# A change to a kernel

A Trainium2 kernel in raw Bass. Each change is traced through the code before it is run; then its result is given, and at the end why.

## The inputs

From the reference program:

~~~python
kernel_name = 'mk_seq_postln_d1_jaxref_r8_44db34'
~~~

The reference program's inputs, by name, type and shape:

~~~text
L0_attn_hidden_states: float32 [2, 1024, 512]
L0_attn_up_w: float32 [128, 512]
L0_attn_gate_w: float32 [128, 512]
L0_attn_local_point: float32 [128]
L0_attn_local_approx_output: float32 [512, 128]
L0_attn_fuse_weight: float32 [512, 128, 6]
L0_attn_discount_factor: float32 [6]
L0_attn_ffn_gate_w: float32 [1248, 512]
L0_attn_ffn_up_w: float32 [1248, 512]
L0_attn_ffn_down_w: float32 [512, 1248]
L0_ffn_c1_w: float32 [16, 512]
L0_ffn_c2_w: float32 [1792, 16]
L0_ffn_w1: float32 [1792, 512]
L0_ffn_w2t: float32 [1792, 512]
~~~

## The kernel

This version passes the check below. Parts that the changes do not touch are left out, as marked.

~~~python
from contextlib import ExitStack, contextmanager
import concourse.bass as bass
from concourse import mybir
F32 = mybir.dt.float32
F16 = mybir.dt.float16
BF16 = mybir.dt.bfloat16
I32 = mybir.dt.int32
U8 = mybir.dt.uint8
ALU = mybir.AluOpType
ACT = mybir.ActivationFunctionType
AX = mybir.AxisListType
ABSMAX = bass.bass_isa.ReduceOp.absmax
P = 128
TOKENS, H, S, G = 2048, 512, 128, 6
F1, F2, RANK, SPARSITY = 1248, 1792, 16, 32
THD, EPS = 2.5, 1e-5
KC = H // P
GT = 512
GROUPS = TOKENS // GT
# ... lines 20 to 22 left out
U1, U2 = C1 // 2, C2 // 2
# ... lines 24 to 36 left out
TERMS = G + 1
RING = 3
XT_AT = W2_AT
FUSE_AT = XT_AT + 2 * KC * GT
# ... lines 41 to 45 left out
HID_SCALE = 2.0 ** -17
CONST_COLS = 4 + SPARSITY + P
MAX_ORDER = [("x", 0), ("t", 0), ("x", 1), ("c1", 0), ("t", 1), ("x", 2), ("t", 2), ("x", 3), ("t", 3), ("w", 0), ("w", 2)]
LOWER = 2.0 ** 34
class Steps:
    def __init__(self, engine, sem):
        self.engine, self.sem, self.base, self.n = engine, sem, 0, 0
    def did(self, instruction):
        instruction.then_inc(self.sem, 1)
        self.n += 1
    def settle(self):
        self.engine.wait_ge(self.sem, self.base + self.n)
    @contextmanager
    def loop(self, start, end, per):
        base, n = self.base, self.n
        with self.engine.Fori(start, end) as i:
# ... lines 62 to 65 left out
def program(nc, x, x_t, ug_t, point, discount, fuse_t, w1_all, c1_rep, c2_rep, w2_all, consts, out):
    ctx = ExitStack()
    with ctx:
        def sb(name, shape, dt):
            return ctx.enter_context(nc.sbuf_tensor(name, shape, dt))
        def sem(name):
            return ctx.enter_context(nc.semaphore(name))
# ... lines 73 to 85 left out
        disc_sb = sb("disc_sb", [P, G], F32)
        sc = sb("sc", [P, 64], F32)
        small = sb("small", [P, 44], F32)
        z_later, z_last, c2_later, c2_last = [const_sb[:, i:i + 1] for i in range(4)]
        rev32 = const_sb[:, 4:4 + SPARSITY]
        ident32 = const_sb[:, 4 + SPARSITY:4 + SPARSITY + P]
        x_part, x_all = sc[:, 0:4], sc[:, 4:8]
        w_part, w_all = sc[:, 8:12], sc[:, 12:16]
        x_exp, x_scale, x_inv = sc[:, 16:20], sc[:, 20:24], sc[:, 24:28]
        w_max, w_exp, w_scale, w_inv = sc[:, 28:30], sc[:, 30:32], sc[:, 32:34], sc[:, 34:36]
        gate_out, up_out, down_out = sc[:, 36:40], sc[:, 40:44], sc[:, 44:48]
        w1_part_max = sc[:, 36:42]
        spare, hid_out = sc[:, 48:52], sc[:, 52:53]
        factor = sc[:, 53:53 + G]
        c1_part, c1_all, c1_exp, c1_scale, c1_inv = [sc[:, i:i + 1] for i in range(59, 64)]
        stats = small[:, 0:24].rearrange("p (t s) -> p t s", t=TPG)
        mv = small[:, 24:32].rearrange("p (t s) -> p t s", t=TPG)
        ve, y, ya = small[:, 32:36], small[:, 36:40], small[:, 40:44]
        t_part, t_all = small[:, 0:4], small[:, 4:8]
# ... lines 105 to 111 stand in the diff
        fuse_raw = [words(FUSE_AT + (m + 1) * H, H) for m in range(TERMS)]
        ug = words(UG_AT, KC * 2 * S)
        def fuse_part(m, part):
            at = 2 * (FUSE_AT + m * H) + part * H
            return big16[:, at:at + H]
        def term_part(m, part, a=0, n=GT):
            at = 2 * (TERM_AT + m * GT) + part * GT + a
            return big16[:, at:at + n]
        term = [work32[:, i * GT:(i + 1) * GT] for i in range(RING)]
        delta, keep, delta_keep = [work32[:, (RING + i) * GT:(RING + i + 1) * GT] for i in range(3)]
        w1_raw = words(W1_AT - W1_SLOT, C1 * W1_SLOT)
        w2_raw = words(W2_AT + W2_SHIFT, C2 * W2_SLOT)
        def w1_part(s, k, part):
            at = 2 * W1_AT + k * 2 * H + part * H
            return lambda a, n: big16[:, bass.ds(s * (2 * W1_SLOT) + (at + a), n)]
        def w2_part(c, k, part):
            at = 2 * W2_AT + k * 2 * H + part * H
            return lambda a, n: big16[:, bass.ds(c * (2 * W2_SLOT) + (at + a), n)]
        def x_part16(g, part, kc, a=0, n=GT):
# ... lines 131 to 136 left out
        c2_raw = spare_x(GROUPS - 2, 0, 2 * F2).bitcast(F32)
        c1_raw = spare_x(GROUPS - 1, 0, 2 * KC * P).bitcast(F32)
        c2_round = spare_x(GROUPS - 1, 2 * KC * P, F2).bitcast(BF16)
# ... lines 140 to 150 left out
        assert a32 + H + 1248 + P // 2 <= W1_AT
        mask_at = 2 * (W1_AT + 5 * W1_SLOT)
        mask = big16[:, mask_at:mask_at + TPG * 2 * P].bitcast(BF16)
        def bank(name):
            return ctx.enter_context(nc.psum_tensor(name, [P, 512], F32))
        pa, pb, pick_a, pick_b = bank("pa"), bank("pb"), bank("pick_a"), bank("pick_b")
        acc = [bank(f"acc{t}") for t in range(TPG)]
        pick_bank = [pick_a, pick_b]
        fuse_in = [sem(f"fuse_in{i}") for i in range(3)]
        vectors_in, small_in, c2_in = sem("vectors_in"), sem("small_in"), sem("c2_in")
        first_in = [sem(f"first_in{kc}") for kc in range(KC)]
        xt_in = [sem("xt_in0"), sem("xt_in1")]
        rows_in = [sem(f"rows_in{g}") for g in range(GROUPS)]
        w1_in = [sem("w1_in0"), sem("w1_in1")]
        w2_in = [sem("w2_in0"), sem("w2_in1")]
        out_done = sem("out_done")
        u_ready, delta_pre_ready, taylor_ready = sem("u_ready"), sem("delta_pre_ready"), sem("taylor_ready")
        term_used = sem("term_used")
        gate_ready, up_ready, down_ready = sem("gate_ready"), sem("up_ready"), sem("down_ready")
        x1t_ready, z_ready, score_ready = sem("x1t_ready"), sem("z_ready"), sem("score_ready")
        hid_ready, sparse_ready = sem("hid_ready"), sem("sparse_ready")
        factor_ready, fuse_hi, u_copied, xhi_ready = sem("factor_ready"), sem("fuse_hi"), sem("u_copied"), sem("xhi_ready")
        term_hi, c2_cast = sem("term_hi"), sem("c2_cast")
        silu_ready, act_hi = sem("silu_ready"), sem("act_hi")
# ... lines 175 to 191 stand in the diff
            return TPG * (1 + GROUPS * phase) + TPG * g + (t + 1)
        act_passed, vector_passed, tensor_passed = sem("act_passed"), sem("vector_passed"), sem("tensor_passed")
        FUSE_LOADS = ((0, 2), (2, 4), (4, TERMS))
        def u_bank(g):
            return (pa, pick_a)[g % 2]
        def delta_bank(g):
            return (pb, pick_b)[g % 2]
        def apart(engine, passed):
            engine.sem_inc(passed, 1)
        block = ctx.enter_context(nc.Block())
        @block.sync
        def _(sp):
            for kc in range(KC):
                sp.dma_start(ug[:, kc * 2 * S:(kc + 1) * 2 * S], ug_t[:, kc * 2 * S:(kc + 1) * 2 * S]).then_inc(first_in[kc], 16)
                sp.dma_start(xt[0][:, kc * GT:(kc + 1) * GT], x_t[:, kc, 0:GT]).then_inc(first_in[kc], 16)
            def load_xt(g):
                sp.dma_start(xt[g % 2].rearrange("p (k t) -> p k t", k=KC),
                             x_t[:, :, g * GT:(g + 1) * GT]).then_inc(xt_in[g % 2], 16)
            def load_rows(g):
                sp.dma_start(rows[:, g * TPG:(g + 1) * TPG, :],
                             x[g * GT:(g + 1) * GT, :].rearrange("(t p) m -> p t m", p=P)).then_inc(rows_in[g], 16)
            for dst, src in ((point_sb[:, :], point), (disc_sb[:, :], discount)):
# ... lines 214 to 219 left out
            sp.dma_start(c2_raw, c2_rep).then_inc(c2_in, 16)
# ... lines 221 to 249 left out
        def _(pe):
            def split_product(dst, weights, g, stop=True):
                apart(pe, tensor_passed)
                for kc in range(KC):
                    for wp, xp in ((0, 0), (0, 1), (1, 0)):
                        mm = nc.tensor.matmul(dst[:, :], weights(wp)(kc * P, P), x_part16(g, xp, kc),
                                              start=(kc == 0 and wp == xp), stop=(stop and kc == KC - 1 and wp == 1))
                return mm
            def second_product(pair, j, weights, first, last, done=None, free=None):
                for t in range(TPG):
                    if free is not None:
                        pe.wait_ge(banks_added, free(t))
                    if t == 0 or free is not None:
                        apart(pe, tensor_passed)
                    for ap, wp in ((0, 0), (0, 1), (1, 0)):
                        mm = nc.tensor.matmul(acc[t][:, :], act_part(pair, j, ap, t * P, P), weights(wp)(0, H),
                                              start=(first and ap == wp), stop=(last and ap == 1))
                    if done is not None:
                        mm.then_inc(done, 1)
            ug_v = ug.rearrange("p (k s) -> p k s", k=KC)
            def up_and_delta(g):
                if g:
                    pe.wait_ge(xt_in[g % 2], (g + 1) // 2 * 16)
                if g >= 2:
                    pe.wait_ge(u_copied, g - 1)
                    pe.wait_ge(delta_ready, g - 1)
# ... lines 276 to 282 left out
            def taylor(g):
                for m in range(TERMS):
                    pe.wait_ge(term_lo, g * TERMS + m + 1)
                    if g == 0:
                        pe.wait_ge(fuse_lo, m + 1)
                    for t in range(TPG):
                        if m == 0:
                            pe.wait_ge(banks_added, g * TPG + t + 1)
                        for tp, fp in ((0, 0), (0, 1), (1, 0)):
                            mm = nc.tensor.matmul(acc[t][:, :], term_part(m, tp, t * P, P), fuse_part(m, fp),
                                                  start=(m == 0 and tp == fp), stop=(m == G and tp == 1))
                        if m == G:
                            mm.then_inc(taylor_ready, 1)
                    if m < G:
# ... lines 297 to 323 left out
            def unit1(g, u, tile=None, start=False):
                for j in range(2):
# ... lines 326 to 330 left out
                    if tile is not None:
# ... lines 332 to 337 left out
                    if tile is not None:
# ... lines 339 to 341 left out
            def down(g, u, kind, tile=None):
                before = g * U1 + u - 1
                for j in range(2):
# ... lines 345 to 351 left out
                    if tile is not None:
# ... lines 353 to 356 left out
            def group1(g):
# ... lines 358 to 361 left out
                with pe.Fori(2, U1) as u:
# ... lines 363 to 366 left out
            pe.wait_ge(delta_ready, GROUPS)
            for u in range(U1):
# ... lines 369 to 375 left out
            pe.wait_ge(c2_stacked, 1)
# ... lines 377 to 379 left out
            with pe.Fori(1, GROUPS - 1) as g:
# ... lines 381 to 384 left out
            def second2(g, u, kind, after_first):
                before = g * U2 + u - 1
                for j in range(2):
# ... lines 388 to 390 left out
                    second_product(before + GROUPS * U1, j, lambda part: w2_part(c, 1, part), first, last,
# ... lines 392 to 404 left out
            def unit2(g, u, after_first, after_hidden, after_third, kind, start=False, by_tile=False):
                for j, dst in enumerate((pa, pb)):
# ... lines 407 to 409 left out
                    hidden(dst, u * 2 + j, g, g * U2 + u, j)
                    (after_first, after_hidden)[j]()
                if kind == "phase 1":
                    before = GROUPS * U1 - 1
# ... lines 414 to 439 left out
            with pe.Fori(0, 2) as g:
# ... lines 441 to 448 left out
                        unit2(g, 4, s(tile, 3), none, none, "middle")
                        transposes(tile + 1, pick_a, tile * PICKS + (PICKS + 3))
                    else:
                        unit2(g + 1, 0, s(tile, 3), none, none, "last")
            for g in (2, 3):
                unit2(g, 1, none, none, none, "first")
                with pe.Fori(2, U2) as u:
                    unit2(g, u, none, none, none, "middle")
                if g == 2:
                    unit2(3, 0, none, none, none, "last")
            before = GROUPS * U2 - 1
            pe.wait_ge(act_lo, N1 + before * 2 + 2)
            for t in range(TPG):
                for j in range(2):
                    for ap, wp in ((0, 0), (0, 1), (1, 0)):
                        mm = nc.tensor.matmul(acc[t][:, :], act_part(before + GROUPS * U1, j, ap, t * P, P),
                                              w2_part(C2 - 2 + j, 1, wp)(0, H), start=False, stop=(j == 1 and ap == 1))
                mm.then_inc(sparse_ready, 1)
        @block.scalar
# ... lines 468 to 473 stand in the diff
                act.activation(fuse_part(m, 0), fuse_raw[m], ACT.Copy, scale=fuse_scale[:, m:m + 1]).then_inc(fuse_hi, 1)
            def x_hi(g, i):
                act.wait_ge(x_scaled, g + 1)
                act.activation(xs[:, bass.ds(g * (2 * KC * GT), KC * GT)], xt[i], ACT.Copy,
                               scale=x_scale[:, bass.ds(g, 1)]).then_inc(xhi_ready, 1)
            def terms_high(g):
                act.wait_ge(u_ready, g + 1)
                act.wait_ge(term_scaled, g + 1)
                if g:
                    act.wait_ge(term_lo, g * TERMS + 1 - RING)
                act.activation(term[g * TERMS % RING], u_bank(g)[:, :], ACT.Copy, scale=t_in[:, g:g + 1]).then_inc(u_copied, 1)
                for m in range(TERMS):
                    n = g * TERMS + m
                    if m:
                        act.wait_ge(terms_ready, g * G + m)
                    else:
                        act.wait_ge(u_copied, g + 1)
                    if g and m < G:
                        act.wait_ge(term_used, (g - 1) * G + m + 1)
# ... lines 493 to 500 stand in the diff
                for d in range(d0, d1):
                    s = C1 - 1 - d
                    for k in range(3):
                        if d:
                            act.wait_ge(w1_lo, 3 * (d - 1) + k + 1)
# ... lines 506 to 511 stand in the diff
            act.wait_ge(c1_scaled, 1)
# ... lines 513 to 527 stand in the diff
                    n = g * C1 + u * 2 + j
                    act.wait_ge(gate_ready, n + 1)
                    if not start:
                        act.wait_ge(act_lo, n - 1)
                    apart(act, act_passed)
                    act.activation(act32[j], pa[:, :], ACT.Silu, scale=gate_out[:, bass.ds(g, 1)]).then_inc(silu_ready, 1)
                    if weights is not None and j == 1:
                        w2_high(weights + W2_FIRST - 1, weights + W2_FIRST)
                    act.wait_ge(swiglu_ready, n + 1)
                    apart(act, act_passed)
                    act.activation(act_part(pair, j, 0), act32[j], ACT.Copy).then_inc(act_hi, 1)
                    if weights is not None and j == 0:
                        w2_high(weights, weights + W2_FIRST - 1)
                    if tile is not None:
                        if j == 0:
                            x1_high(tile)
                        else:
                            x1t_copy(g - 1, u - 1, pick_a)
                if weights is not None:
                    w2_high(weights + W2_FIRST, W2_UNIT if weights == 0 else C2)
            def x1_high(tile):
                act.wait_ge(x1_ready, tile + 1)
                apart(act, act_passed)
                act.activation(x1_part[0], rows[:, bass.ds(tile, 1), :].rearrange("p a m -> p (a m)"), ACT.Copy,
                               scale=X1_SCALE).then_inc(x1_hi, 1)
            def x1t_copy(g, t, src):
                act.wait_ge(x1t_ready, g * TPG + (t + 1))
                apart(act, act_passed)
                dst = xs[:, bass.ds(g * (2 * KC * GT), 2 * KC * GT)].rearrange("p (k t) -> p k t", k=2 * KC)
                act.activation(dst[:, :, bass.ds(t * P, P)], src[:, :].bitcast(F16).rearrange("p (k t) -> p k t", k=2 * KC),
                               ACT.Copy).then_inc(x1t_copied, 1)
            def w2_high(c0, c1):
                act.wait_ge(w_scaled, 2)
                with act.Fori(c0, c1) as c:
                    for k in range(2):
                        act.wait_ge(w2_lo, c * 2 + (k + 1))
                        apart(act, act_passed)
# ... lines 565 to 573 stand in the diff
            act.wait_ge(w2_lo, 2 * C2 + 4)
            with act.Fori(1, GROUPS - 1) as g:
                with act.Fori(1, U1) as u:
                    swiglu(g, u, tile=g * TPG + u - (TPG + 1))
                swiglu(g + 1, 0)
            with act.Fori(1, U1) as u:
                swiglu(GROUPS - 1, u, tile=u + (GROUPS - 1) * TPG - (TPG + 1))
            def hidden(g, u, t=None):
                for j in range(2):
                    n = g * C2 + u * 2 + j
                    act.wait_ge(hid_ready, n + 1)
                    act.wait_ge(act_lo, N1 + n - 1)
                    apart(act, act_passed)
                    act.activation(act32[j], (pa, pb)[j][:, :], ACT.Relu, scale=HID_SCALE)
                    act.activation(act_part(GROUPS * U1 + g * U2 + u, j, 0), (pa, pb)[j][:, :], ACT.Relu,
                                   scale=HID_SCALE).then_inc(act_hi, 1)
                if t is not None:
                    x1_high(t + (GROUPS - 1) * TPG)
                    x1t_copy(GROUPS - 1, t, pick_a)
            with act.Fori(0, 2) as g:
                hidden(g, 0)
                for i in range(2):
                    hidden(g, 3 * i + 1, g * 2 + i)
                    hidden(g, 3 * i + 2)
                    hidden(g, 3 * i + 3)
            with act.Fori(2, GROUPS) as g:
                with act.Fori(0, U2) as u:
                    hidden(g, u)
        @block.gpsimd
        def _(pool):
            def reduce_max(i):
                what, col = MAX_ORDER[i]
                part, whole = {"x": (x_part, x_all), "t": (t_part, t_all), "w": (w_part, w_all), "c1": (c1_part, c1_all)}[what]
                pool.wait_ge(max_part, i + 1)
                nc.gpsimd.partition_all_reduce(whole[:, col:col + 1], part[:, col:col + 1], P, ABSMAX).then_inc(max_ready, 1)
# ... lines 609 to 628 stand in the diff
        def _(dve):
            v = nc.vector
            steps = Steps(dve, vstep)
            step, settle = steps.did, steps.settle
            dve.sem_inc(banks_added, TPG)
            dve.sem_inc(score_used, PICKS)
            dve.sem_inc(w2_lo, 4)
            def power_scales(m, e, s, inv, signal):
                m, e, s, inv = (a.bitcast(I32) for a in (m, e, s, inv))
                step(v.tensor_scalar(e, m, 0x7F800000, None, ALU.bitwise_and))
                settle()
                step(v.tensor_scalar(e, e, float((127 - 40) << 23), float((127 + 40) << 23), ALU.max, ALU.min))
                settle()
                step(v.tensor_scalar(inv, e, float(-(TOP << 23)), None, ALU.add))
                v.tensor_scalar(s, e, -1.0, float((254 + TOP) << 23), ALU.mult, ALU.add).then_inc(signal, 1)
            def take_tile(tile, t, scalar):
                r = rows[:, bass.ds(tile, 1), :].rearrange("p a m -> p (a m)")
                v.scalar_tensor_tensor(out=r, in0=acc[t][:, :], scalar=scalar, in1=r,
                                       op0=ALU.mult, op1=ALU.add).then_inc(banks_added, 1)
# ... lines 648 to 651 left out
            def rest_c2():
                dve.wait_ge(c2_cast, 1)
                v.scalar_tensor_tensor(out=c2_raw, in0=c2_round, scalar=c2_later, in1=c2_raw,
                                       op0=ALU.mult, op1=ALU.add).then_inc(c2_rest, 1)
            def stack_c2():
                dve.wait_ge(c2_cast, 2)
                v.scalar_tensor_tensor(out=c2_stack[:, :], in0=c2_round, scalar=c2_last, in1=c2_raw,
                                       op0=ALU.mult, op1=ALU.add).then_inc(c2_stacked, 1)
            def w1_max(i):
                dve.wait_ge(w1_in[i // 3], 16)
                at = (i // 3 * 5 + i % 3 * 2) * W1_SLOT
                n = (1 if i % 3 == 2 else 2) * W1_SLOT
                step(v.tensor_reduce(w1_part_max[:, i:i + 1], w1_raw[:, at:at + n], axis=AX.X, op=ALU.max,
                                     apply_absolute_value=True))
            def w1_low(d0, d1):
                for d in range(d0, d1):
                    s = C1 - 1 - d
                    for k in range(3):
                        dve.wait_ge(w1_hi, 3 * d + k + 1)
                        v.scalar_tensor_tensor(out=w1_part(s, k, 1)(0, H), in0=w1_raw[:, s * W1_SLOT + k * H:s * W1_SLOT + (k + 1) * H],
                                               scalar=w_scale[:, 0:1], in1=w1_part(s, k, 0)(0, H),
                                               op0=ALU.mult, op1=ALU.subtract).then_inc(w1_lo, 1)
            def scale_phase1():
                dve.wait_ge(max_ready, MAX_ORDER.index(("w", 0)) + 1)
                power_scales(w_all[:, 0:1], w_exp[:, 0:1], w_scale[:, 0:1], w_inv[:, 0:1], w_scaled)
            def scale_phase1_sums():
                dve.wait_ge(w_scaled, 1)
                dve.wait_ge(x_scaled, GROUPS)
                settle()
                step(v.tensor_scalar(gate_out, x_inv, w_inv[:, 0:1], None, ALU.mult))
                step(v.tensor_scalar(up_out, x_scale, w_scale[:, 0:1], 2.0 ** -59, ALU.mult, ALU.mult))
                settle()
                step(v.scalar_tensor_tensor(out=spare, in0=gate_out, scalar=2.0 ** 59, in1=gate_out, op0=ALU.mult, op1=ALU.mult))
                settle()
                step(v.tensor_scalar(down_out, spare, w_inv[:, 0:1], None, ALU.mult))
                settle()
# ... lines 688 to 692 left out
            def scale_fuse():
                dve.wait_ge(factor_ready, 1)
                step(v.tensor_reduce(factor_max, factor, axis=AX.X, op=ALU.max))
                settle()
                step(v.tensor_reduce(f_max, f_part, axis=AX.X, op=ALU.max))
                settle()
                step(v.scalar_tensor_tensor(out=f_max, in0=factor_max, scalar=1.0, in1=f_max, op0=ALU.max, op1=ALU.mult))
                settle()
                power_scales(f_max, f_exp, f_scale, f_inv, f_scaled)
                dve.wait_ge(f_scaled, 1)
                step(v.tensor_copy(fuse_scale[:, 0:1], f_scale))
                v.tensor_scalar(fuse_scale[:, 1:TERMS], factor, f_scale, None, ALU.mult).then_inc(fuse_scaled, 1)
# ... lines 705 to 712 left out
            def measure(g):
                dve.wait_ge(u_ready, g + 1)
                step(v.tensor_reduce(u_max, u_bank(g)[:, :], axis=AX.X, op=ALU.max, apply_absolute_value=True))
                dve.wait_ge(vectors_in, 16 * 2)
                dve.wait_ge(delta_pre_ready, g + 1)
                v.tensor_scalar(delta, delta_bank(g)[:, :], point_sb[:, 0:1], None, ALU.subtract).then_inc(delta_ready, 1)
                dve.wait_ge(delta_ready, g + 1)
                step(v.tensor_reduce(d_max, delta, axis=AX.X, op=ALU.max, apply_absolute_value=True))
            def bound_terms(g):
                settle()
                step(v.tensor_scalar(k_two, d_max, THD, 1.0, ALU.min, ALU.max))
                step(v.tensor_tensor(d_two, d_max, d_max, ALU.mult))
                settle()
                step(v.tensor_tensor(k_two, k_two, k_two, ALU.mult))
                step(v.tensor_tensor(d_two, d_two, d_two, ALU.mult))
                settle()
                step(v.scalar_tensor_tensor(out=d_two, in0=d_two, scalar=1.0, in1=k_two, op0=ALU.max, op1=ALU.mult))
                settle()
                step(v.scalar_tensor_tensor(out=d_two, in0=d_two, scalar=f_inv, in1=u_max, op0=ALU.mult, op1=ALU.mult))
                settle()
                v.tensor_copy(t_part[:, g:g + 1], d_two).then_inc(max_part, 1)
            def scale_terms(g):
                dve.wait_ge(max_ready, MAX_ORDER.index(("t", g)) + 1)
# ... lines 736 to 745 stand in the diff
                    if m == 1:
                        dve.wait_ge(u_copied, g + 1)
                    else:
                        dve.wait_ge(terms_ready, g * G + m - 1)
# ... lines 750 to 764 stand in the diff
                        take_taylor(0)
                    elif m == 2:
                        x_low(1)
                    elif m == 3:
# ... lines 769 to 792 stand in the diff
                hi = xs[:, (g * 2 * KC) * GT:((g * 2 + 1) * KC) * GT]
                v.scalar_tensor_tensor(out=lo, in0=xt[g % 2], scalar=x_scale[:, g:g + 1], in1=hi,
                                       op0=ALU.mult, op1=ALU.subtract).then_inc(xlo_ready, 1)
            def scale_c1():
                dve.wait_ge(max_ready, MAX_ORDER.index(("c1", 0)) + 1)
                power_scales(c1_all, c1_exp, c1_scale, c1_inv, c1_scaled)
            def low_c1():
                dve.wait_ge(c1_hi, 1)
                v.scalar_tensor_tensor(out=c1_parts[:, KC * P:2 * KC * P], in0=c1_raw, scalar=c1_scale,
                                       in1=c1_parts[:, 0:KC * P], op0=ALU.mult, op1=ALU.subtract).then_inc(c1_lo, 1)
            def take_taylor(g):
                dve.wait_ge(rows_in[g], 16)
                for t in range(TPG):
                    dve.wait_ge(taylor_ready, g * TPG + t + 1)
                    take_tile(g * TPG + t, t, t_inv[:, g:g + 1])
            for g in range(GROUPS):
                if g == 1:
                    x_low(0)
                x_max(g)
                if g == 0:
                    fuse_max(0)
                if g == 1:
                    small_constants()
                    v.tensor_reduce(c1_part, c1_raw, axis=AX.X, op=ALU.max, apply_absolute_value=True).then_inc(max_part, 1)
                measure(g)
                if g == 0:
                    fuse_max(1)
# ... lines 820 to 828 stand in the diff
            scale_phase1()
            scale_phase1_sums()
            w1_low(*W1_PLAN[0])
            take_taylor(GROUPS - 1)
            def swiglu(g, u, j):
                n = g * C1 + u * 2 + j
                dve.wait_ge(up_ready, n + 1)
                dve.wait_ge(silu_ready, n + 1)
                v.scalar_tensor_tensor(out=act32[j], in0=pb[:, :], scalar=up_out[:, bass.ds(g, 1)], in1=act32[j],
                                       op0=ALU.mult, op1=ALU.mult).then_inc(swiglu_ready, 1)
            def row(g, t):
                return rows[:, bass.ds(g * TPG + t, 1), :].rearrange("p a m -> p (a m)")
            def take(g, ready, scalar, tiles=range(TPG)):
                for t in tiles:
                    dve.wait_ge(ready, g * TPG + (t + 1))
                    take_tile(g * TPG + t, t, scalar)
            def moments(g, phase, tiles=range(TPG)):
                for t in tiles:
                    dve.wait_ge(banks_added, added(phase, g, t))
                    apart(dve, vector_passed)
                    step(v.bn_stats(stats[:, t, :], row(g, t)))
                settle()
# ... lines 851 to 853 left out
            def normalise(g, signal, tiles=range(TPG)):
                at = slice(tiles[0], tiles[-1] + 1)
                ve_, y_, ya_ = ve[:, at], y[:, at], ya[:, at]
                settle()
                step(v.tensor_scalar(ve_, mv[:, at, 1], EPS, None, ALU.add))
                settle()
                step(v.tensor_scalar(ya_.bitcast(I32), ve_.bitcast(I32), 1, None, ALU.logical_shift_right))
                settle()
                step(v.tensor_scalar(y_.bitcast(I32), ya_.bitcast(I32), -1.0, float(0x5F3759DF), ALU.mult, ALU.add))
                settle()
                for _ in range(NEWTON):
                    step(v.scalar_tensor_tensor(out=ya_, in0=y_, scalar=-0.5, in1=y_, op0=ALU.mult, op1=ALU.mult))
                    settle()
                    step(v.tensor_tensor(ya_, ya_, ve_, ALU.mult))
                    settle()
                    step(v.scalar_tensor_tensor(out=y_, in0=ya_, scalar=1.5, in1=y_, op0=ALU.add, op1=ALU.mult))
                    settle()
                for t in tiles:
                    v.tensor_scalar(row(g, t), row(g, t), mv[:, t, 0:1], y[:, t:t + 1],
                                    ALU.subtract, ALU.mult).then_inc(signal, 1)
            NEWTON = 3
            NORM_STEPS = 2 * TPG + 3 + 3 * NEWTON
            def x1_low(tile):
                dve.wait_ge(x1_hi, tile + 1)
                v.scalar_tensor_tensor(out=x1_part[1], in0=rows[:, bass.ds(tile, 1), :].rearrange("p a m -> p (a m)"),
                                       scalar=X1_SCALE, in1=x1_part[0], op0=ALU.mult, op1=ALU.subtract).then_inc(x1_lo, 1)
            def stack_z(tile, src):
# ... lines 881 to 883 left out
                settle()
                step(v.scalar_tensor_tensor(out=z_rest, in0=z_hi, scalar=z_later, in1=z, op0=ALU.mult, op1=ALU.add))
                settle()
                step(v.tensor_copy(z_mid, z_rest))
                settle()
                v.scalar_tensor_tensor(out=z_stack, in0=z_mid, scalar=z_last, in1=z_rest,
                                       op0=ALU.mult, op1=ALU.add).then_inc(z_stacked, 1)
            Z_STEPS, PICK_STEPS = 3, 3
            def pick(tile, k, src):
# ... lines 893 to 899 left out
                settle()
                v.tensor_tensor(h, s, block_max[b].unsqueeze(2).broadcast_to([P, PB, SPARSITY]), ALU.is_equal).then_inc(score_used, 1)
                dve.wait_ge(score_used, PICKS + q + 1)
                step(v.tensor_tensor(r, h, rev16[:, :].unsqueeze(1).broadcast_to([P, PB, SPARSITY]), ALU.mult))
                settle()
                step(v.tensor_reduce(winner[:, bass.ds(tile, 1), k * PB:(k + 1) * PB].rearrange("p a b -> p (a b)"), r,
                                     axis=AX.X, op=ALU.max))
            def w2_low(c0, c1):
                dve.wait_ge(w_scaled, 2)
                with dve.Fori(c0, c1) as c:
                    for k in range(2):
                        dve.wait_ge(w2_hi, c * 2 + (k + 1))
                        v.scalar_tensor_tensor(out=w2_part(c, k, 1)(0, H), in0=big32[:, bass.ds(c * W2_SLOT + (W2_AT + W2_SHIFT + k * H), H)],
                                               scalar=w_scale[:, 1:2], in1=w2_part(c, k, 0)(0, H),
                                               op0=ALU.mult, op1=ALU.subtract).then_inc(w2_lo, 1)
            def w2_max(i):
                dve.wait_ge(w2_in[i // 2], 16)
                quarter = C2 * W2_SLOT // 4
                step(v.tensor_reduce(x_part[:, i:i + 1], w2_raw[:, i * quarter:(i + 1) * quarter], axis=AX.X,
                                     op=ALU.max, apply_absolute_value=True))
            def scale_phase2():
                settle()
                v.tensor_reduce(w_part[:, 2:3], x_part, axis=AX.X, op=ALU.max).then_inc(max_part, 1)
                dve.wait_ge(max_ready, len(MAX_ORDER))
                power_scales(w_all[:, 2:3], w_exp[:, 1:2], w_scale[:, 1:2], w_inv[:, 1:2], w_scaled)
                settle()
                dve.wait_ge(w_scaled, 2)
                step(v.scalar_tensor_tensor(out=hid_out, in0=w_inv[:, 1:2], scalar=2.0 ** 8, in1=w_inv[:, 1:2],
                                            op0=ALU.mult, op1=ALU.mult))
            for u in range(U1):
# ... lines 930 to 947 stand in the diff
                    scale_phase2()
                if u == U1 - 1:
                    w2_low(W2_FIRST, W2_UNIT)
            swiglu(1, 0, 0)
            w2_low(W2_UNIT, W2_UNIT + W2_FIRST)
            swiglu(1, 0, 1)
            w2_low(W2_UNIT + W2_FIRST, C2)
            dve.wait_ge(w2_lo, 2 * C2 + 4)
            step(v.tensor_scalar(lower16, ident32, -LOWER, None, ALU.mult))
            def unit1(g, u, tile, nxt=None):
                stack_z(tile, pick_b)
                pick(tile, 0, pick_a)
                swiglu(g, u, 0)
                pick(tile, 1, pick_b)
                if nxt is not None:
                    x1_low(nxt)
                pick(tile, 2, pick_a)
                swiglu(g, u, 1)
                pick(tile, 3, pick_b)
            TILE_STEPS = Z_STEPS + PICKS * PICK_STEPS
            def group1(g):
                moments(g - 1, 1)
                swiglu(g, 1, 0)
                normalise(g - 1, x1_ready)
                swiglu(g, 1, 1)
                x1_low(g * TPG - TPG)
                with steps.loop(2, U1, TILE_STEPS) as u:
# ... lines 975 to 982 left out
            def make_mask(g, u):
                if not (isinstance(g, int) and isinstance(u, int) and g == u == 0):
                    dve.wait_ge(hid_ready, (g * U2 + u) * 2)
# ... lines 986 to 991 left out
            settle()
# ... lines 993 to 1024 left out
            settle()
            for g in (2, 3):
                make_mask(g, 1)
                norm_phase2(g - 1)
                with dve.Fori(2, U2) as u:
# ... lines 1030 to 1043 left out
        for at, cut in ((0, piece // 3), (2, piece % 3)):
# ... lines 1045 to 1049 left out
def kernel(L0_attn_hidden_states, L0_attn_up_w, L0_attn_gate_w, L0_attn_local_point, L0_attn_local_approx_output,
# ... lines 1051 to 1070 left out
    arrays = {
# ... lines 1072 to 1075 left out
        "discount": np.tile(a(L0_attn_discount_factor).reshape(1, G), (P, 1)),
# ... lines 1077 to 1090 left out
~~~

## The check

Each version is built for the chip and then run in the instruction-level simulator with its race detector on. The run must end, and the outputs must be finite and agree with the reference within bounds. A version can fail by a data race, a semaphore race, a deadlock, NaN or inf, wrong values, a read of memory that it has not written, or a refusal by the build. The simulator fills memory that was never written with NaN and refuses most reads of bytes that still belong to an earlier tile.

## Change 1, to the kernel above

~~~diff
--- before.py
+++ after.py
@@ -105,7 +105,7 @@
         t_exp, t_scale, t_inv, t_in = small[:, 8:12], small[:, 12:16], small[:, 16:20], small[:, 20:24]
         f_part, f_max, f_exp, f_scale, f_inv = small[:, 24:27], small[:, 27:28], small[:, 28:29], small[:, 29:30], small[:, 30:31]
         fuse_scale = small[:, 31:31 + TERMS]
-        u_max, d_max, d_two, k_two, factor_max = [small[:, i:i + 1] for i in range(38, 43)]
+        u_max, d_max, d_two, k_two, factor_max, silu_first = [small[:, i:i + 1] for i in range(38, 44)]
         def words(at, n):
             return big32[:, at:at + n]
         xt = [words(XT_AT + i * KC * GT, KC * GT) for i in range(2)]
@@ -175,17 +175,17 @@
         w1_hi, w2_hi = sem("w1_hi"), sem("w2_hi")
         x1_hi, x1t_copied, c1_hi = sem("x1_hi"), sem("x1t_copied"), sem("c1_hi")
         act_lo, max_ready, term_lo = sem("act_lo"), sem("max_ready"), sem("term_lo")
+        fuse_lo, keep_step, kept = sem("fuse_lo"), sem("keep_step"), sem("kept")
         vstep = sem("vstep")
         delta_ready, terms_ready, banks_added = sem("delta_ready"), sem("terms_ready"), sem("banks_added")
-        u_measured, term_scaled, fuse_scaled, fuse_lo, c2_rest = [
-            sem(n) for n in ("u_measured", "term_scaled", "fuse_scaled", "fuse_lo", "c2_rest")]
+        term_scaled, fuse_scaled, c2_rest = sem("term_scaled"), sem("fuse_scaled"), sem("c2_rest")
         max_part, x_scaled, w_scaled, xlo_ready = sem("max_part"), sem("x_scaled"), sem("w_scaled"), sem("xlo_ready")
         w1_lo, w2_lo, swiglu_ready = sem("w1_lo"), sem("w2_lo"), sem("swiglu_ready")
         x1_ready, x1_lo, z_stacked, score_used = sem("x1_ready"), sem("x1_lo"), sem("z_stacked"), sem("score_used")
         c1_scaled, c1_lo = sem("c1_scaled"), sem("c1_lo")
         f_scaled, t_scaled = sem("f_scaled"), sem("t_scaled")
         c2_stacked, mask_ready, rows_out = sem("c2_stacked"), sem("mask_ready"), sem("rows_out")
-        W2_UNIT, W2_FIRST = 6, 3
+        W2_UNIT, W2_FIRST = 7, 3
         W1_PLAN = ((0, 2), (2, 4), (4, 6), (6, 8), (8, 10))
         N1 = GROUPS * C1
         def added(phase, g, t):
@@ -468,6 +468,7 @@
         def _(act):
             act.wait_ge(vectors_in, 16 * 2)
             act.activation(factor, disc_sb[:, :], ACT.Exp, scale=-1.0).then_inc(factor_ready, 1)
+            act.activation(silu_first, disc_sb[:, 0:1], ACT.Silu)
             def fuse_high(m):
                 if m:
                     act.wait_ge(fuse_lo, m)
@@ -493,8 +494,8 @@
                     elif g:
                         act.wait_ge(taylor_ready, g * TPG)
                     act.activation(term_part(m, 0), term[n % RING], ACT.Copy).then_inc(term_hi, 1)
-                    if g == 0:
-                        fuse_high(m)
+                    if g == 0 and m < G:
+                        fuse_high(m + 1)
                     if g == 1 and m == 1:
                         x_hi(1, 1)
             def w1_high(d0, d1):
@@ -506,6 +507,7 @@
                         act.activation(w1_part(s, k, 0)(0, H), w1_raw[:, s * W1_SLOT + k * H:s * W1_SLOT + (k + 1) * H],
                                        ACT.Copy, scale=w_scale[:, 0:1]).then_inc(w1_hi, 1)
             act.wait_ge(fuse_scaled, 1)
+            fuse_high(0)
             terms_high(0)
             x_hi(0, 0)
             terms_high(1)
@@ -513,15 +515,13 @@
             act.activation(c1_parts[:, 0:KC * P], c1_raw, ACT.Copy, scale=c1_scale).then_inc(c1_hi, 1)
             act.wait_ge(c2_in, 16)
             act.activation(c2_round, c2_raw, ACT.Copy).then_inc(c2_cast, 1)
+            terms_high(2)
             act.wait_ge(c2_rest, 1)
             act.activation(c2_round, c2_raw, ACT.Copy).then_inc(c2_cast, 1)
-            terms_high(2)
-            act.wait_ge(c2_stacked, 1)
-            x_hi(2, 0)
             terms_high(3)
-            x_hi(3, 1)
             act.wait_ge(w_scaled, 1)
             w1_high(*W1_PLAN[0])
+            w1_high(*W1_PLAN[1])
             def swiglu(g, u, start=False, tile=None, weights=None):
                 pair = g * U1 + u
                 for j in range(2):
@@ -565,9 +565,11 @@
                         act.activation(w2_part(c, k, 0)(0, H), big32[:, bass.ds(c * W2_SLOT + (W2_AT + W2_SHIFT + k * H), H)],
                                        ACT.Copy, scale=w_scale[:, 1:2]).then_inc(w2_hi, 1)
             for u in range(U1):
-                if u == 0:
-                    w1_high(*W1_PLAN[1])
                 swiglu(0, u, start=(u == 0), weights=0 if u == U1 - 1 else None)
+                if u == 1:
+                    act.wait_ge(c2_stacked, 1)
+                    x_hi(2, 0)
+                    x_hi(3, 1)
                 if u < 3:
                     w1_high(*W1_PLAN[2 + u])
             swiglu(1, 0, weights=W2_UNIT)
@@ -609,20 +611,33 @@
             def low(pair, j, n):
                 pool.wait_ge(act_hi, n + 1)
                 nc.gpsimd.tensor_tensor(act_part(pair, j, 1), act32[j], act_part(pair, j, 0), ALU.subtract).then_inc(act_lo, 1)
+            def keep_delta(g, m):
+                if m == 0:
+                    pool.wait_ge(delta_ready, g + 1)
+                    nc.gpsimd.tensor_tensor(keep, delta, delta, ALU.mult).then_inc(keep_step, 1)
+                elif m == 1:
+                    pool.wait_ge(keep_step, 2 * g + 1)
+                    nc.gpsimd.tensor_scalar(keep, keep, THD * THD, None, ALU.is_le).then_inc(keep_step, 1)
+                elif m == 2:
+                    pool.wait_ge(keep_step, 2 * g + 2)
+                    if g:
+                        pool.wait_ge(terms_ready, g * G)
+                    nc.gpsimd.tensor_tensor(delta_keep, delta, keep, ALU.mult).then_inc(kept, 1)
             def terms_low(g):
                 for m in range(TERMS):
                     n = g * TERMS + m
                     pool.wait_ge(term_hi, n + 1)
                     nc.gpsimd.tensor_tensor(term_part(m, 1), term[n % RING], term_part(m, 0), ALU.subtract).then_inc(term_lo, 1)
+                    keep_delta(g, m)
             for i in range(len(MAX_ORDER) - 1):
                 reduce_max(i)
                 if MAX_ORDER[i][0] == "t":
                     terms_low(MAX_ORDER[i][1])
-            with pool.Fori(0, 3) as u:
+            with pool.Fori(0, 4) as u:
                 for j in range(2):
                     low(u, j, u * 2 + j)
             reduce_max(len(MAX_ORDER) - 1)
-            with pool.Fori(3, GROUPS * (U1 + U2)) as u:
+            with pool.Fori(4, GROUPS * (U1 + U2)) as u:
                 for j in range(2):
                     low(u, j, u * 2 + j)
         @block.vector
@@ -736,10 +751,6 @@
                 power_scales(t_all[:, g:g + 1], t_exp[:, g:g + 1], t_scale[:, g:g + 1], t_inv[:, g:g + 1], t_scaled)
                 dve.wait_ge(t_scaled, g + 1)
                 v.tensor_tensor(t_in[:, g:g + 1], t_scale[:, g:g + 1], f_inv, ALU.mult).then_inc(term_scaled, 1)
-            def keep_delta():
-                step(v.scalar_tensor_tensor(out=keep, in0=delta, scalar=-THD, in1=delta, op0=ALU.is_ge, op1=ALU.mult))
-                settle()
-                step(v.scalar_tensor_tensor(out=delta_keep, in0=delta, scalar=THD, in1=keep, op0=ALU.is_le, op1=ALU.mult))
             def make_terms(g):
                 for m in range(1, TERMS):
                     n = g * TERMS + m
@@ -750,15 +761,17 @@
                     if n >= RING:
                         dve.wait_ge(term_lo, n + 1 - RING)
                     if m == 5:
-                        settle()
+                        dve.wait_ge(kept, g + 1)
                     v.tensor_tensor(term[n % RING], term[(n - 1) % RING], delta_keep if m >= 5 else delta,
                                     ALU.mult).then_inc(terms_ready, 1)
                     if g == 0:
-                        fuse_low(m - 1)
+                        fuse_low(m)
                     else:
                         between_terms(g, m)
-                if g == 0:
-                    fuse_low(G)
+            def fuse_low(m):
+                dve.wait_ge(fuse_hi, m + 1)
+                v.scalar_tensor_tensor(out=fuse_part(m, 1), in0=fuse_raw[m], scalar=fuse_scale[:, m:m + 1], in1=fuse_part(m, 0),
+                                       op0=ALU.mult, op1=ALU.subtract).then_inc(fuse_lo, 1)
             def between_terms(g, m):
                 if g == 1:
                     if m == 1:
@@ -769,24 +782,19 @@
                         scale_c1()
                     elif m == 6:
                         low_c1()
+                elif g == 2:
+                    if m == 1:
+                        w1_max(0)
+                    elif m == 2:
+                        take_taylor(1)
+                    elif m == 3:
                         rest_c2()
-                elif g == 2:
-                    if m in (1, 2):
-                        w1_max(m - 1)
-                    elif m == 3:
-                        take_taylor(1)
-                    elif m == 4:
-                        stack_c2()
-                    elif m == 5:
-                        w1_max(2)
+                    elif m > 3 and m < 6:
+                        w1_max(m - 3)
                 elif m == 3:
                     take_taylor(2)
                 elif m > 3:
                     w1_max(m - 1)
-            def fuse_low(m):
-                dve.wait_ge(fuse_hi, m + 1)
-                v.scalar_tensor_tensor(out=fuse_part(m, 1), in0=fuse_raw[m], scalar=fuse_scale[:, m:m + 1], in1=fuse_part(m, 0),
-                                       op0=ALU.mult, op1=ALU.subtract).then_inc(fuse_lo, 1)
             def x_low(g):
                 dve.wait_ge(xhi_ready, g + 1)
                 lo = xs[:, ((g * 2 + 1) * KC) * GT:((g * 2 + 2) * KC) * GT]
@@ -820,9 +828,10 @@
                     fuse_max(2)
                     scale_fuse()
                 bound_terms(g)
-                keep_delta()
                 scale_terms(g)
                 power_scales(x_all[:, g:g + 1], x_exp[:, g:g + 1], x_scale[:, g:g + 1], x_inv[:, g:g + 1], x_scaled)
+                if g == 0:
+                    fuse_low(0)
                 make_terms(g)
             settle()
             v.tensor_reduce(w_part[:, 0:1], w1_part_max, axis=AX.X, op=ALU.max).then_inc(max_part, 1)
@@ -930,18 +939,19 @@
                 if u == 0:
                     w1_low(*W1_PLAN[1])
                 swiglu(0, u, 0)
-                if u == 1:
-                    x_low(2)
-                    x_low(3)
                 if u == 3:
+                    w2_max(0)
                     w2_max(1)
                 if u == U1 - 1:
                     w2_low(0, W2_FIRST)
                 swiglu(0, u, 1)
+                if u == 1:
+                    x_low(2)
+                    x_low(3)
                 if u < 3:
                     w1_low(*W1_PLAN[2 + u])
-                if u == 2:
-                    w2_max(0)
+                if u == 0:
+                    stack_c2()
                 if u == 3:
                     w2_max(2)
                     w2_max(3)
~~~

### Trace

1. The hunks in order.
- `silu_first` names small column 43.
- Semaphores: `keep_step` and `kept` are new, `u_measured` goes, `fuse_lo` moves. `W2_UNIT` goes from 6 to 7.
- ACT adds one Silu into `silu_first`.
- `fuse_high(0)` runs before `terms_high(0)`, and `fuse_high(m + 1)` runs after term m.
- The second c2 cast follows `terms_high(2)`. `x_hi(2)` and `x_hi(3)` move into phase 1 after `swiglu(0, 1)`. W1_PLAN[1] is raised before the loop.
- Pool gains `keep_delta(g, m)` over keep, delta and delta_keep. Its last max now follows four units.
- DVE loses `keep_delta`, waits for `kept` at m == 5, and shifts `fuse_low`. It re-spreads `w1_max`, `take_taylor(1)`, `rest_c2` and `stack_c2`. It also moves `x_low(2)`, `x_low(3)` and `w2_max(0)`.

2. Column 43. `small` has 44 columns; `fuse_scale` takes 31..37 and the five scalars 38..42, so 43 is in range. `ya` (40:44) later covers it, written by DVE in `normalise`. Is the ACT write ordered before that? It carries no increment, but later ACT instructions signal on completion (`fuse_hi`, `silu_ready`), and the ACT queue is strict FIFO. DVE waits for many of those before phase 1 moments. Nobody reads the value. The input `disc_sb` is covered by `vectors_in` at 32.

3. Fuse memory. `fuse_part(m, ·)` covers words FUSE_AT+m·H onward, which is `fuse_raw[m-1]`. So writing part m requires `fuse_low(m-1)` to have finished reading. `fuse_high(m)` waits `fuse_lo >= m`, which holds it. Part 0 lies between xt and raw 0. `fuse_high(0)` follows `fuse_scaled`, so the scales are written.

4. Fuse handshake by hand.
- ACT does fuse_high(0) (fuse_hi 1), term 0 and term_hi 1, then fuse_high(1) waits fuse_lo 1.
- DVE does fuse_low(0) on fuse_hi 1 (fuse_lo 1), then m=1: term 1, then fuse_low(1) on fuse_hi 2, which ACT gives after fuse_lo 1.
- Middle m=3: ACT has given fuse_hi 4 after term 2, which needs fuse_lo 3 from DVE's m=2 trip.
- Last: ACT m=5 issues fuse_high(6), needing fuse_lo 6 from DVE m=5. DVE m=6 needs fuse_hi 7. At ACT m=6, `m < G` is false.
Seven highs and seven lows, with no cycle. PE waits `fuse_lo, m + 1`, so both parts are present.

5. Pool `keep_delta`. Values: delta² <= 6.25 gives 1 or 0, and the product with delta equals delta inside ±2.5, else 0. The old pair of comparisons gave the same up to rounding at the edge. All operands are fp32 in SBUF, none in PSUM, so Pool can reach them.
Semaphores: two `keep_step` increments per group. For g=0 the waits are 1 and 2, for g=3 they are 7 and 8, from Pool itself in sequence. The Trainium skill's GPSIMD page says consecutive Pool instructions are no barrier between cores; here each dependent pair also has an explicit wait.

6. Hazards on delta, keep and delta_keep. Can `measure(g+1)` overwrite delta while Pool reads it? DVE passes `wait_ge(kept, g + 1)` at m=5 first, and that final multiply started after `keep_step` 2g+2, so the first read is also complete. Can Pool overwrite delta_keep while DVE multiplies terms 5 and 6 of group g-1? Pool waits `terms_ready, g * G`, which counts all six. keep's next write comes behind term_hi of the next group, which descends from `kept`.

7. Can `kept` deadlock? It needs term_hi for m=2, which needs terms_ready for m=2. DVE reaches m=5 after term_lo through m=2, and Pool issues keep_delta(g, 2) right after that term_lo. `delta_ready` g+1 was reached before the t max. It closes.

8. Settles removed with the DVE routine. `t_inv` is written as a step, and the following x `power_scales` settles before any `take_taylor`. `f_inv` for `t_in` is settled in `bound_terms`. `x_inv` is settled in `scale_phase1_sums`. d_max is settled at the head of `bound_terms`. delta has its own `delta_ready` wait.

9. c2 chain. ACT makes cast 1 before `terms_high(2)`. DVE's `rest_c2` at g=2, m=3 waits cast 1, which does not depend on group 2. ACT finishes `terms_high(2)`, waits c2_rest 1, and makes cast 2, so c2_round is not overwritten while being read. `stack_c2` after swiglu(0,0,1) waits cast 2. c2_raw's own rewrite is ordered through c2_rest and cast 2.

10. x_hi(2), x_hi(3) overwrite c2_raw, c1_raw and c2_round. ACT waits `c2_stacked, 1`; DVE's `low_c1`, `rest_c2` and `stack_c2` all precede that signal. Cycle? ACT reaches x_hi after swiglu(0,1) is whole; DVE's x_low(2) now comes after swiglu(0,1,1). Its former place before that call would have blocked, but the diff moved it. `xhi_ready` reaches 3 and 4 in order.

11. `w2_raw` shares memory with `xt[1]`, so the w2 loads must wait for x_low(3). The sync lines are left out.

12. w1 maxima: g=2 gives 0 at m=1 and 1, 2 at m=4, 5; g=3 gives 3, 4, 5. All six columns are written. `take_taylor(1)` at g=2, m=2 needs group 1's terms only, and those are done.

13. W1_PLAN[1] on ACT: it already stood before swiglu(0,0), so the issue order is unchanged. PLAN[3] on ACT follows x_hi, and on DVE it follows x_low. They match.

14. Pool's last max. Four units need act_hi 8, which ACT gives after swiglu_ready 8. DVE issues swiglu(0,3,1) before `scale_phase2`, which waits max_ready 11. With three units or four there is no wait back on w_scaled 2 before u=4. The second loop starts at 4, so no unit is skipped.

15. W2_UNIT = 7, with C2 = 14. ACT converts 0-1, 2, 3-6, then 7-8, 9, 10-13. DVE does 0-2 before swiglu(0,4,1), 3-6 after, then 7-9 and 10-13. ACT's chunk 2 precedes its wait for swiglu_ready of j=1, which matches DVE doing lows 0-2 first. The total of w2_lo is 28+4, equal to the awaited `2 * C2 + 4`.

16. Weighing. No visible wait lacks its increment, and no moved access loses its guard. The riskiest new access is Pool's read of delta and write of delta_keep beside DVE, closed by `dve.wait_ge(kept, g + 1)` and `pool.wait_ge(terms_ready, g * G)`. The unseen sync waits and the placement of c2_stack remain the residual risk. The forecast is that the version passes.

Verdict before the run: it passes the check (chance of passing: 82 in 100).

### Result

The version passed the check. It also gave the right result on a Trainium2 chip.

## Why change 1 passed

A near version deadlocked:

~~~text
DeadlockException: Deadlock detected!
simulate(): machine quiescent with 19 timeline(s) still parked — deadlock:
  core 0 I-185: parked on SemWait { wait: SyncWait { sync_type: semaphore, id: 149, ant_name: Some("term_lo"), wait_mode: sem_ge_imm, wait_value: Some(5), wait_reg: None }, receive_overhead_ns: 12 }
  core 0 I-5486: parked on SemWait { wait: SyncWait { sync_type: semaphore, id: 155, ant_name: Some("terms_ready"), wait_mode: sem_ge_imm, wait_value: Some(4), wait_reg: None }, receive_overhead_ns: 8 }
[cut]
~~~

From that version to this one (the hunks that bear on the fault; 11 others are left out):

~~~diff
--- before.py
+++ after.py
@@ -774,5 +765,12 @@
                     v.tensor_tensor(term[n % RING], term[(n - 1) % RING], delta_keep if m >= 5 else delta,
                                     ALU.mult).then_inc(terms_ready, 1)
-                    between_terms(g, m)
+                    if g == 0:
+                        fuse_low(m)
+                    else:
+                        between_terms(g, m)
+            def fuse_low(m):
+                dve.wait_ge(fuse_hi, m + 1)
+                v.scalar_tensor_tensor(out=fuse_part(m, 1), in0=fuse_raw[m], scalar=fuse_scale[:, m:m + 1], in1=fuse_part(m, 0),
+                                       op0=ALU.mult, op1=ALU.subtract).then_inc(fuse_lo, 1)
             def between_terms(g, m):
                 if g == 1:
~~~

The easiest break is in DVE's `make_terms`, which fills the gaps between terms with work taken from other groups. `between_terms` has no case for g=0: its last branches, `elif m == 3: take_taylor(2)` and `elif m > 3: w1_max(m - 1)`, catch every group other than 1 and 2. This version keeps g=0 out with `if g == 0: fuse_low(m)` and `else: between_terms(g, m)`. The passing kernel had the same branch, with `fuse_low(m - 1)`.

The near version had no `fuse_low` at this place in DVE's code and called `between_terms(g, m)` for every group. At g=0, m=3 DVE would issue term 3, bringing `terms_ready` to 3, then enter `take_taylor(2)`. That waits for `rows_in[2]` and for `taylor_ready` at 2*4+1=9, while PE has not completed even group 0.

The message fits. ACT needs `terms_ready` 4 for term 4 (likely I-5486), and Pool has lowered only terms 0 to 3, so PE's wait for `term_lo` 5 in `taylor(0)` stays parked (likely I-185). DVE's own parked wait is in the cut part of the message. The deciding rule comes from the code: an in-order queue must not wait for a result that needs its own later instructions.

The trace in hindsight. The forecast was right. Step 4 came nearest to the deciding place: it runs DVE's g=0 trips as term then `fuse_low`, and finds seven highs and seven lows. It never names the `else` that keeps `between_terms` away from g=0, and step 12 checks only g=2 and g=3, so the fall-through to `take_taylor(2)` went unseen. Step 10 did close a real cycle: `x_low(2)` before `swiglu(0, 1, 1)` would wait for `xhi_ready` 3, which ACT gives only after that call. Step 11 rested on left-out sync lines for the w2 loads. The pass settles that doubt and the `c2_stack` placement for the simulator; the chip run reports a right result.

To carry over. When work interleaved in an unrolled loop is moved to another engine, run the helper called between trips for every group index, including those that fall to its last `elif`, and check that each wait it reaches can be met by work already issued.
